# A change to a kernel

A Trainium2 kernel in raw Bass. Each change is traced through the code before it is run; then its result is given, and at the end why.

## The inputs

From the reference program:

~~~python
kernel_name = 'mk_vit_tower_postln_d1_tok_img768_r4_d5e3ba'
~~~

The reference program's inputs, by name, type and shape:

~~~text
x: float32 [64, 3, 96, 96]
L0_tok_W: float32 [192, 768]
L0_tok_b: float32 [192]
L0_attn_w_qkv: float32 [192, 576]
L0_attn_w_proj: float32 [192, 192]
L0_attn_b_proj: float32 [192]
L0_attn_temperature: float32 [12, 1, 1]
L0_ffn_input_ids: int32 [1, 512]
L0_ffn_gate_w: float32 [192, 8]
L0_ffn_gate_bias: float32 [8]
L0_ffn_w1: float32 [8, 192, 768]
L0_ffn_w2: float32 [8, 768, 192]
L0_ffn_w3: float32 [8, 192, 768]
L0_ffn_w1s: float32 [192, 768]
L0_ffn_w2s: float32 [768, 192]
L0_ffn_w3s: float32 [192, 768]
~~~

## The kernel

This version passes the check below. Parts that the changes do not touch are left out, as marked.

~~~python
from contextlib import ExitStack
import numpy as np
import concourse.bass as bass
from concourse import mybir
ALU = mybir.AluOpType
ACT = mybir.ActivationFunctionType
AX = mybir.AxisListType
F32 = mybir.dt.float32
F16 = mybir.dt.float16
I32 = mybir.dt.int32
IMAGES, CHAN, SIDE, PATCH = 64, 3, 96, 16
GRID = SIDE // PATCH
N = GRID * GRID
TOKENS = IMAGES * N
D_IN = CHAN * PATCH * PATCH
C = 192
KI = D_IN // 128
HC = C // 2
HEADS, HD = 12, 16
HH = 3
TRIPLES = HEADS // HH
RT = 64 + HH * HD
ROWS = HH * N
G = 8
GT = G * N
GROUPS = IMAGES // G
TM = 96
GTILES = GT // TM
E, I = 8, 768
IC = I // 128
XT = 128
SHT = TOKENS // XT
RTILES = (2 * TOKENS + E * (XT - 1)) // XT
ALLT = SHT + RTILES
SH1 = 12
SCALE = HD ** -0.5
EPS = 1e-5
LIMIT = 10.0
SILU_LIMIT = LIMIT / (1.0 + float(np.exp(-LIMIT)))
BIG = 1e30
C1 = 128
C2 = C - C1
UPW = 2 * I
DNW = IC * C
STW = 2 * UPW + DNW
TAIL, MAIN, DOWN = 0, UPW, 2 * UPW
MAIN_LO, DOWN_LO = STW, STW + UPW
WF = STW + UPW + DNW
XS = 1024.0
HS = 256.0
WS = 2.0 ** 14
SILU_S, CLIP_HI, CLIP_LO, H_S, Y_S = range(5)
NSC = 5
ROUTE_G = 20
ROUTE_GS = 9
HX = 4 * C1
DX = HX + 16
HW = DX // 2
ROW_ID, ROW_W = HX // 2, HX // 2 + 1
def _columns(fields):
    at, out = 0, {}
    for name, width in fields:
        out[name] = (at, at + width)
        at += width
    return out, at
PAR, PAR_W = _columns([
    ("wtok", KI * C), ("wq", 2 * 2 * RT), ("wk", 2 * 2 * RT), ("wv", 2 * C), ("wproj", 2 * C),
    ("btok", 2), ("bproj", 2), ("wgate", 2 * E), ("temp", TRIPLES), ("gbias", E)])
TOK_W = PAR["wtok"][1]
WARM = 16
FLIGHT = 6
SLOTS = [(a, min(a + 6, RTILES)) for a in range(0, RTILES, 6)]
CON, CON_W = _columns([
    ("ident", 128), ("before", XT), ("eye", N), ("qmask", HH), ("omask", HH), ("rank8", E),
    ("rowid", SHT), ("padid", 1), ("steps", SHT), ("tileno", RTILES), ("upto", E * E), ("below", E * E)])
def build_program(nc, xT, params, consts, w_all, out, xbuf, dbuf, rbuf):
    ctx = ExitStack()
    def sb(name, shape, dt=F32):
        return ctx.enter_context(nc.sbuf_tensor(name, shape, dt))
    def sem(name):
        return ctx.enter_context(nc.semaphore(name))
    with ctx:
        W16 = sb("W16", [128, (E + 1) * WF], F16)
        stage = sb("stage", [128, STW])
        mains = stage[:, MAIN:STW], W16[:, E * WF:(E + 1) * WF].bitcast(F32)[:, 0:UPW + DNW]
        par = sb("par", [128, PAR_W])
        con = sb("con", [128, CON_W])
        wsq = sb("wsq", [128, 2])
        wstat = sb("wstat", [128, 4])
        wscale = sb("wscale", [128, 1])
        rscale = sb("rscale", [128, E + 1])
        shc = sb("shc", [128, NSC])
        tile_w = sb("tile_w", [1, RTILES], I32)
        sct = sb("sct", [128, NSC, RTILES])
        ones = sb("ones", [128, 128])
        mhalf = sb("mhalf", [128, 3 * E])
        phalf = sb("phalf", [TM, GTILES * E])
# ... lines 98 to 105 left out
        wgt = sb("wgt", [XT, 2, SHT])
        slot_raw = sb("slot", [XT, RTILES * 2])
        slot_ys = sb("slot_ys", [XT, RTILES])
        fnm = sb("fnm", [128, SHT])
        fstats = sb("fstats", [128, SHT, 6])
# ... lines 111 to 113 left out
        A_SIZES = [("xin", (128, KI, GT)), ("hT", (HC, 2, G, 64)), ("qblk", (RT, 2, G, ROWS)), ("kT", (RT, 2, 2, GT)),
# ... lines 115 to 120 left out
        B_FROM = sum(int(np.prod(dict(A_SIZES)[n][1:])) for n in ("xin", "hT", "qblk", "kT"))
        F_SIZES = [("xT16", 4 * XT), ("hhT1", I), ("sg", I), ("hhT0", I), ("up", I), ("hsp0", I), ("yy", 2 * C)]
        H_FROM = sum(n for _, n in F_SIZES)
        arena = sb("arena", [128, max(arena_w + HW, H_FROM + SHT * (HW + C))])
        def view(v, shape):
            if len(shape) == 1:
                return v
            names = [f"d{i}" for i in range(len(shape))]
            return v.rearrange(f"p ({' '.join(names)}) -> p {' '.join(names)}", **dict(zip(names, shape)))
        a_at, at = {}, 0
        A = {}
# ... lines 132 to 139 left out
        S, PT = [A["S0"], A["S1"]], [A["PT0"], A["PT1"]]
        smax, ssum, h1g, stats, mv, veps, rstd, ntemp = (A[n] for n in ("smax", "ssum", "h1g", "stats", "mv", "veps",
                                                                        "rstd", "ntemp"))
        def over(name, offset, shape, dt=F32):
            n = int(np.prod(shape)) * (2 if dt == F16 else 4) // 4
            v = arena[:, a_at[name] + offset:a_at[name] + offset + n]
            return view(v.bitcast(F16) if dt == F16 else v, shape)
        f_at = dict(zip([n for n, _ in F_SIZES], np.cumsum([0] + [n for _, n in F_SIZES]).tolist()))
        def front(name, shape, dt=F32):
            at = f_at[name]
            v = arena[:, at:at + dict(F_SIZES)[name]]
            return view(v.bitcast(F16) if dt == F16 else v, shape)
        PSP = 1536
# ... lines 153 to 165 left out
        EARLY = 3
        x16 = view(W16[:, E * WF + 2 * (UPW + DNW):(E + 1) * WF], (EARLY, HX))
        x32 = view(arena[:, f_at["hhT1"]:f_at["hhT1"] + EARLY * C], (EARLY, C))
        slot = view(slot_raw[:, :], (RTILES, 2))
        assert WF == SHT * C * 2
        fin = view(W16[:, WF:2 * WF].bitcast(F32), (SHT, C))
        SE = SHT * E
        def routing(at, *shape):
            return view(par[:, at:at + int(np.prod(shape))], shape)
        R3 = routing(0, SHT, 3, E)
        own_at = 3 * SE
        small_at = 9 * SE
        assert small_at + 3 * RTILES + 2 * SHT + 5 * E <= PSP and RTILES * E <= 3 * SE
        bank = [ctx.enter_context(nc.psum_tensor(f"bank{i}", [128, 512], F32)) for i in range(8)]
        wtotal = bank[5][:, 500:501]
# ... lines 181 to 183 left out
        def P(name):
            a, b = PAR[name]
            return par[:, a:b]
        def K(name):
            a, b = CON[name]
            return con[:, a:b]
# ... lines 190 to 267 left out
        s_x32 = sem("early_rows_in")
        s_x16h = sem("early_rows_hi")
        s_x16 = sem("early_rows_split")
        s_h16h = sem("rows_hi")
        s_h16 = sem("rows_split")
        s_sl = [sem(f"slots_in{c}") for c in range(len(SLOTS))]
        s_hhi = sem("h_hi")
        s_hlo = sem("h_lo")
        s_yd = sem("y_done")
        s_y = [sem(f"y_read{b}") for b in range(2)]
        s_yo = [sem(f"y_out{i}") for i in range(2)]
        s_shc = sem("shared_scales")
        s_wy = sem("slot_scales")
        s_ao = sem("shared_rows_out")
        s_f = [sem(f"chosen_rows_in{i}") for i in range(3)]
        s_fa = sem("rows_added")
        s_fnm = sem("final_mean_rstd")
        s_fst = sem("final_stats")
        s_fag = sem("final_mean_var")
        s_fv = sem("final_var")
        s_fr = sem("final_rstd")
        s_fn = sem("final_rows")
        s_fnl = sem("last_final_rows")
        s_fo = sem("output_stored")
        def wait_apart(eng, signal, count):
            count = count if isinstance(count, int) else eng.compute_val(count)
            eng.wait_ge(s_par, 32)
            eng.wait_ge(signal, count)
        def first(i):
            return isinstance(i, int) and i == 0
        def x_landed(i, b):
            return (i - b) * 8 + 16
        def tiles_from(eng, lo, hi, body):
            if lo % 2:
                body(lo, 1)
                lo += 1
            if (hi - lo) // 2 > 0:
                with eng.Fori(0, (hi - lo) // 2) as it:
                    body(it * 2 + lo, 0)
                    body(it * 2 + (lo + 1), 1)
            if (hi - lo) % 2:
                body(hi - 1, 0)
        def fours_from(eng, lo, hi, body):
            if lo % 2:
                body(lo, 1)
                lo += 1
            if hi - lo >= 4:
                with eng.Fori(0, (hi - lo) // 4) as it:
                    for k in range(4):
                        body(it * 4 + (lo + k), k % 2)
            for i in range(hi - (hi - lo) % 4, hi):
                body(i, i % 2)
        def landed(scatters, m):
            return 16 * len(range(m, scatters, FLIGHT))
        def total(q):
            return fin if q < 2 else acc
        def y_done(i):
            return i - i % 2 + 4
        SH2 = SH1 + RTILES
        ZPART = RTILES // (GROUPS - 2)
        BATCHES = [(0, 6), (6, 12), (12, 18)]
        LATE = SHT - 2
        FUSED = SHT - 4
        NORMS = [(0, 6), (6, 12), (12, LATE), (LATE, SHT)]
        RUNS = [(0, 0, 9), (0, 9, SHT), (1, 0, 9), (1, 9, SHT)]
        EMBED_AFTER = (1, 2, 4, 5, 6, 7)
        ROUTER_AFTER = (4, 5, 7)
        STRAIGHT = SH1
        block = ctx.enter_context(nc.Block())
        @block.sync
        def _(sp):
            def load_group(g):
                sp.dma_start(xin, xT[:, :, bass.ds(g * GT, GT)].rearrange("c p n -> p c n")).then_inc(s_xin, 16)
            def load_main(e, odd):
                sp.dma_start(mains[odd], w_all[bass.ds(e, 1), :, MAIN:STW]
                             .rearrange("o p n -> p (o n)")).then_inc(s_wmain[odd], 16)
            def load_tail(e):
                sp.dma_start(stage[:, TAIL:MAIN], w_all[bass.ds(e, 1), :, TAIL:MAIN]
                             .rearrange("o p n -> p (o n)")).then_inc(s_wtail, 16)
            def zero_rows(tile, tiles):
                sp.dma_start(dbuf[bass.ds(tile * XT, tiles * XT), :].rearrange("(t p) n -> p t n", p=128),
                             zero.rearrange("p (o n) -> p o n", o=1).to_broadcast([128, tiles, HW])
                             ).then_inc(s_zfill, 16)
            def zero_spare():
                sp.dma_start(xbuf[TOKENS:TOKENS + XT, :], zero[:, 0:C]).then_inc(s_zfill, 16)
            def store_group(g):
                sp.wait_ge(s_h1, g * GTILES + GTILES)
                sp.dma_start(xbuf[bass.ds(g * GT, GT), :].rearrange("(t p) n -> p t n", p=TM),
                             h1g).then_inc(s_h1o, 16)
            def store_choice(g):
                sp.wait_ge(s_rc, g + 1)
                sp.dma_start(rbuf[bass.ds(g * GT, GT), :].rearrange("(t p) n -> p t n", p=TM),
                             rout[:, :, :, :].rearrange("p t w e -> p t (w e)")).then_inc(s_rco, 16)
            sp.dma_start(par[:, 0:TOK_W], params[:, 0:TOK_W]).then_inc(s_wtok, 16)
            load_group(0)
            sp.dma_start(par[:, TOK_W:PAR_W], params[:, TOK_W:PAR_W]).then_inc(s_par, 16)
            sp.dma_start(con[:, :], consts).then_inc(s_par, 16)
            load_main(0, 0)
            load_tail(0)
            sp.wait_ge(s_tok, 2)
            load_group(1)
            load_main(1, 1)
            sp.wait_ge(s_pad, 1)
            zero_rows(ZPART * (GROUPS - 2), RTILES - ZPART * (GROUPS - 2))
            zero_spare()
            def group(g, odd, load=True, choice=True, store=True, main=True):
                if load:
                    sp.wait_ge(s_tok, g * 2 + 4)
                    load_group(g + 2)
                wait_apart(sp, s_wlo, g * 2 + 1)
                load_tail(g + 1)
                if main:
                    wait_apart(sp, s_wlo, g * 2 + 2)
                    load_main(g + 2, odd)
                if choice:
                    zero_rows((g - 1) * ZPART, ZPART)
                    store_choice(g - 1)
                if store:
                    store_group(g)
            group(0, 0, choice=False)
            with sp.Fori(0, 2) as it:
                group(it * 2 + 1, 1)
                group(it * 2 + 2, 0)
            group(5, 1)
            sp.wait_ge(s_tok, 2 * GROUPS)
# ... lines 393 to 395 left out
            def turn_x(n, b, rows):
                if not (isinstance(n, int) and n < 2):
                    wait_apart(sp, s_ud, n * 4 - 4)
                sp.dma_start_transpose(xT16[:, b].rearrange("p z c n -> p (z c) n"), rows).then_inc(s_xl[b], 16)
            def shared_rows(n):
                if isinstance(n, int):
                    return x16[:, n, :] if n < EARLY else h16[:, n, 0:HX]
                return h16_raw.bitcast(F16)[:, bass.ds(n * DX, HX)]
            def turn_h(i, b):
                if not (isinstance(i, int) and i < 2):
                    wait_apart(sp, s_yd, i - 1)
                wait_apart(sp, s_hlo, i * 2 + 2)
                sp.dma_start_transpose(hhT[b].rearrange("p q z c n -> p (q z c) n"),
                                       hsp[b].rearrange("p q z n -> p (q z n)")).then_inc(s_hT16[b], 16)
            def load_h1(q):
                lo, hi = BATCHES[q]
                sp.dma_start(h1[:, lo:hi, :], xbuf[lo * XT:hi * XT, :].rearrange("(k p) n -> p k n", p=XT)
                             ).then_inc(s_h1in[q], 16)
# ... lines 414 to 445 left out
            def next_x(skipped):
                def body(n, b):
                    turn_x(n, b, shared_rows(n - skipped))
                    turn_h(n - 2, b)
                return body
            def load_slots(t, b):
                turn_x(t + SH1, b, dbuf[bass.ds(t * XT, XT), 0:HX // 2].bitcast(F16))
            def next_slots(n, b):
                load_slots(n - SH1, b)
                turn_h(n - 2, b)
# ... lines 456 to 461 left out
            tiles_from(sp, SH1 + 1, SH2, next_slots)
            tiles_from(sp, SH2, ALLT, next_x(RTILES))
            for i in range(ALLT - 2, ALLT):
                turn_h(i, i % 2)
# ... lines 466 to 474 left out
        def _(pe):
            def embed(g, mt):
                def wait():
                    if mt == 0:
                        pe.wait_ge(s_xin, g * 16 + 16)
                    if not first(g):
                        pe.wait_ge(s_v, g * 2)
                def chunk(c):
                    if c == 0:
                        wait()
                    m = pe.matmul(bank[mt][0:HC, 0:GT], wtok[:, c, mt * HC:(mt + 1) * HC], xin[:, c, :],
                                  start=(c == 0), stop=(c == KI - 1))
                    if c == KI - 1:
                        m.then_inc(s_tok, 1)
# ... lines 489 to 530 left out
            def probsT(g, h):
                wait_apart(pe, s_pn[h], g + 1)
                for pair in range(2):
                    for j in range(2):
                        for tp in range(2):
                            at = ((j * 2 + tp) * 2 + pair) * 2
                            src = S[h][:, at:at + 2, :].rearrange("p r m -> p (r m)")
                            m = pe.transpose(bank[2 + pair][:, (tp * 2 + j) * ROWS:(tp * 2 + j + 1) * ROWS],
                                             src, ident[0:ROWS, 0:ROWS])
                    m.then_inc(s_T, 1)
# ... lines 541 to 573 left out
            def router_T(g, b0=2):
                pe.wait_ge(s_h1, g * GTILES + GTILES)
                for t in range(GTILES):
                    for c in range(2):
                        at = ((t % 2) * 2 + c) * TM
                        m = pe.transpose(bank[b0 + t // 2][0:HC, at:at + TM],
                                         h1g[:, t, c * HC:(c + 1) * HC], ident[0:TM, 0:TM])
                    if t > 0:
                        m.then_inc(s_hTd, 1)
            def router_tile(g, t, o, scores_read):
                if t == 0:
                    pe.wait_ge(s_h1T, g * 2 + 2)
                    if scores_read is not None:
                        pe.wait_ge(s_sm, scores_read)
                for c in range(2):
                    m = pe.matmul(o[:, t * E:(t + 1) * E], h1T[:, t, c, :], wgate[0:HC, c, :],
                                  start=(c == 0), stop=(c == 1))
                if t == GTILES - 1:
                    m.then_inc(s_lg, 1)
            def weights_sum(e, o):
                pe.wait_ge(s_wm, e * 2 + 2)
                for part in range(2):
                    m = pe.matmul(o, ones[:, :], wsq[:, part:part + 1], start=(part == 0), stop=(part == 1),
                                  skip_group_check=True)
                m.then_inc(s_wM, 1)
# ... lines 599 to 624 left out
            def D(i, b, off):
                pe.wait_ge(s_hT16[b], (i - b) * 8 + 16)
                pe.wait_ge(s_y[b], i - b + 2)
                for ic in range(IC):
                    for z, (lo, at) in enumerate(((0, DOWN), (0, DOWN_LO), (1, DOWN))):
                        m = pe.matmul(bank[6 + b][:, 0:C], hhT[b][:, ic // 3, lo, ic % 3, :], W16[:, bass.ds(off + at + ic * C, C)],
                                      start=(ic == 0 and z == 0), stop=(ic == IC - 1 and z == 2))
                m.then_inc(s_yd, 1)
            def shared(i):
                return 0
            def expert_of(i):
                return pe.value_load(tile_w[0:1, bass.ds(i - SH1, 1)], min_val=0, max_val=E * WF)
            def step(i, b, prev, cur):
                cur = cur(i)
                U(i, b, cur)
                if not (isinstance(i, int) and i < 2):
                    D(i - 2, b, prev(i - 2))
# ... lines 642 to 700 left out
        def _(act):
            AC = nc.scalar
            def hT_out(g, parts=(0, 1)):
                if not first(g) and 0 in parts:
                    act.wait_ge(s_h0b, g)
                for mt in parts:
                    act.wait_ge(s_tok, g * 2 + mt + 1)
                    AC.activation(hT[:, mt, :, 0:N], bank[mt][0:HC, 0:GT].rearrange("p (b n) -> p b n", b=G),
                                  ACT.Identity, bias=P("btok")[0:HC, mt:mt + 1]).then_inc(s_hT, 1)
            def q_out(g):
                for tp in range(2):
                    act.wait_ge(s_qk, g * 4 + 1 + tp)
                    for hh in range(HH):
                        m = AC.activation(qblk[:, tp].rearrange("p b (h n) -> p h b n", h=HH)[:, hh],
                                          bank[tp][0:RT, 0:GT].rearrange("p (b n) -> p b n", b=G), ACT.Copy,
                                          scale=K("qmask")[0:RT, hh:hh + 1])
                    m.then_inc(s_q, 1)
            def k_out(g):
                for tp in range(2):
                    act.wait_ge(s_qk, g * 4 + 3 + tp)
                    for j, (lo, hi) in enumerate(((0, 64), (64, RT))):
                        AC.copy(kT[lo:hi, tp, j, :], bank[6 + tp][lo:hi, 0:GT]).then_inc(s_k, 1)
            def v_out(g):
                for half in range(2):
                    act.wait_ge(s_vd, g * 2 + half + 1)
                    AC.copy(vv[:, half * 2:half * 2 + 2, :],
                            bank[half][:, 0:2 * C].rearrange("p (a n) -> p a n", a=2)).then_inc(s_v, 1)
            def exps(g, h):
                act.wait_ge(s_sub, g * 2 + h + 1)
                AC.activation(S[h][:, :, 0:N], S[h][:, :, 0:N], ACT.Exp).then_inc(s_ex, 1)
            def probsT_out(g, h):
                for pair in range(2):
                    act.wait_ge(s_T, g * 4 + h * 2 + pair + 1)
                    AC.copy(PT[h][:, pair, :], bank[2 + pair][:, 0:TRIPLES * ROWS]).then_inc(s_PT, 1)
            def h1T_out(g, b0=2):
                act.wait_ge(s_hTd, g * 2 + 1)
                AC.copy(h1T[:, 0:2, :, :], bank[b0][0:HC, 0:4 * TM]
                        .rearrange("p (t c n) -> p t c n", t=2, c=2)).then_inc(s_h1T, 1)
                act.wait_ge(s_hTd, g * 2 + 2)
                AC.copy(h1T[:, 2, :, :], bank[b0 + 1][0:HC, 0:2 * TM]
                        .rearrange("p (c n) -> p c n", c=2)).then_inc(s_h1T, 1)
            def logits_out(g, src=logits):
                act.wait_ge(s_lg, g + 1)
                if not first(g):
                    act.wait_ge(s_rc, g)
                AC.activation(rl[:, 1, :], src, ACT.Abs).then_inc(s_ra, 1)
                AC.copy(rl[:, 0, :], src).then_inc(s_lgr, 1)
                act.wait_ge(s_ra, g * 3 + 1)
                AC.activation(rl[:, 2, :], rl[:, 1, :], ACT.Exp, scale=-1.0).then_inc(s_ra, 1)
            def softplus_ln(g):
                act.wait_ge(s_ra, g * 3 + 2)
                AC.activation(rl[:, 3, :], rl[:, 2, :], ACT.Ln, bias=ones[0:TM, 0:1]).then_inc(s_ra, 1)
            def weights_hi(e, odd, parts=(0, 1)):
                wait_apart(act, s_ws, e + 1)
                for part in parts:
                    a, b, staged = ((MAIN, STW, mains[odd]), (TAIL, MAIN, stage[:, TAIL:MAIN]))[part]
                    AC.activation(W16[:, bass.ds(e * WF + a, b - a)], staged, ACT.Copy,
                                  scale=wscale[:, 0:1]).then_inc(s_whi, 1)
# ... lines 759 to 769 left out
            def early_hi():
                act.wait_ge(s_x32, 16)
                AC.activation(x16[:, :, 0:C], x32, ACT.Copy, scale=XS)
                AC.activation(x16[:, :, C:2 * C1], x32[:, :, C1:C], ACT.Copy, scale=XS).then_inc(s_x16h, 1)
            def rows_hi(q):
                lo, hi = BATCHES[q]
                act.wait_ge(s_h1in[q], 16)
                AC.activation(h16[:, lo:hi, 0:C], h1[:, lo:hi, :], ACT.Copy, scale=XS)
                AC.activation(h16[:, lo:hi, C:2 * C1], h1[:, lo:hi, C1:C], ACT.Copy, scale=XS).then_inc(s_h16h, 1)
# ... lines 779 to 803 left out
            def scale(i, c):
                if isinstance(i, int) and (i < SH1 or i >= SH2):
                    return shc[:, c:c + 1]
                return sct[:, c, bass.ds(i - SH1, 1)]
            def silu(i, col):
                for n in range(2):
                    if not first(i):
                        act.wait_ge(s_h, i * 2 + n - 1)
                    wait_apart(act, s_ud, n + 1 if first(i) else i * 4 + 2 * n + 1)
                    AC.activation(sg[:, n * (I // 2):(n + 1) * (I // 2)], bank[n][:, 0:I // 2], ACT.Silu,
                                  scale=col).then_inc(s_sg, 1)
            def h_hi(i, b, col):
                for q in range(2):
                    if not (isinstance(i, int) and i < 2):
                        act.wait_ge(s_hT16[b], (i - b) * 8)
                    wait_apart(act, s_h, i * 2 + q + 1)
                    AC.activation(hsp[b][:, q, 0, :], up[:, q * (I // 2):(q + 1) * (I // 2)], ACT.Copy,
                                  scale=col).then_inc(s_hhi, 1)
            def y_out(i, b, reused=True):
                if reused:
                    act.wait_ge(s_yo[b], (i - (SH1 + b)) * 8)
                act.wait_ge(s_wy, i - (SH1 - 1))
                wait_apart(act, s_yd, i + 1)
                AC.activation(yy[:, b, :], bank[6 + b][:, 0:C], ACT.Copy,
                              scale=slot_ys[:, bass.ds(i - SH1, 1)]).then_inc(s_y[b], 2)
            def final_norm(q):
                lo, hi = NORMS[q]
                rows = total(q)
                act.wait_ge(s_fnm, q + 1)
                for k in range(lo, hi):
                    m = AC.activation(rows[:, k, :], rows[:, k, :], ACT.Identity, scale=frs[:, k:k + 1],
                                      bias=fnm[:, k:k + 1])
                m.then_inc(s_fn, 1)
            def step(i, b, cur):
                silu(i, scale(i, SILU_S) if cur else shc[:, SILU_S:SILU_S + 1])
                h_hi(i, b, scale(i, H_S) if cur else shc[:, H_S:H_S + 1])
            act.wait_ge(s_par, 32)
            act.wait_ge(s_zero, 1)
            hT_out(0)
            q_out(0)
            k_out(0)
            v_out(0)
            weights_squares(0, 0)
            group(0, 0, start=True)
            group(1, 1)
            with act.Fori(0, 2) as it:
                group(it * 2 + 2, 0)
                group(it * 2 + 3, 1)
            group(6, 0)
            group(GROUPS - 1, 1, last=True)
            act.wait_ge(s_shc, 1)
            act.wait_ge(s_h0b, GROUPS)
            silu(0, shc[:, SILU_S:SILU_S + 1])
            AC.activation(table[:, 0:1], ones[:, 0:1], ACT.Exp)
            weights_squares(E, 0, (1,))
            h1T_out(GROUPS - 1, 4)
            weights_squares(E, 0, (0,))
            logits_out(GROUPS - 1, logits_last)
            softplus_ln(GROUPS - 1)
            AC.activation(table[:, 1:2], ones[:, 0:1], ACT.Sqrt)
            h_hi(0, 0, shc[:, H_S:H_S + 1])
            act.wait_ge(s_rg, (GROUPS - 1) * ROUTE_G + ROUTE_GS)
            AC.activation(rl[:, 9, :], rl[:, 6, :], ACT.Sqrt).then_inc(s_sq, 1)
            silu(1, shc[:, SILU_S:SILU_S + 1])
            rows_hi(0)
            weights_hi(E, 0)
            h_hi(1, 1, shc[:, H_S:H_S + 1])
            rows_hi(1)
            silu(2, shc[:, SILU_S:SILU_S + 1])
            h_hi(2, 0, shc[:, H_S:H_S + 1])
            rows_hi(2)
            tiles_from(act, 3, SH1, lambda i, b: step(i, b, False))
            def shared_out(lo, hi):
                for k in (hi - 2, hi - 1):
                    act.wait_ge(s_y[k % 2], y_done(k))
                AC.dma_start(xbuf[lo * XT:hi * XT, :].rearrange("(k p) n -> p k n", p=XT),
                             acc[:, lo:hi, :]).then_inc(s_ao, 16)
            act.wait_ge(s_pos, 2)
            for i in range(SH1, SH1 + 4):
                step(i, i % 2, True)
                if i == SH1:
                    shared_out(0, SH1 // 2)
                if i >= SH1 + 2:
                    y_out(i - 2, i % 2, reused=False)
                if i == SH1 + 2:
                    shared_out(SH1 // 2, SH1)
            def routed(i, b):
                step(i, b, True)
                y_out(i - 2, b)
            tiles_from(act, SH1 + 4, SH2, routed)
            for i in (SH2, SH2 + 1):
                step(i, i % 2, False)
                y_out(i - 2, i % 2)
            tiles_from(act, SH2 + 2, ALLT - 1, lambda i, b: step(i, b, False))
            step(ALLT - 1, (ALLT - 1) % 2, False)
            for q in range(len(NORMS) - 1):
                final_norm(q)
        @block.vector
        def _(dve):
            V = nc.vector
            def mask_max(g, h):
                dve.wait_ge(s_S, g * 2 + h + 1)
                s = S[h][:, :, 0:N]
                by_bank = s.rearrange("p (j t b) m -> p t b j m", j=2, t=2)
                for tp in range(2):
                    m = V.tensor_tensor(by_bank[:, tp],
                                        bank[4 + 2 * h + tp][0:ROWS, 0:8 * N].rearrange("p (b j m) -> p b j m", b=4, j=2),
                                        tmask[:, :, tp, :].rearrange("p j (o m) -> p o j m", o=1)
                                        .to_broadcast([ROWS, 4, 2, N]), ALU.mult)
                m.then_inc(s_sm, 1)
                dve.wait_ge(s_sm, g * 2 + h + 1)
                V.tensor_reduce(smax[:, h, :], s, AX.X, ALU.max).then_inc(s_mx, 1)
                dve.wait_ge(s_mx, g * 2 + h + 1)
                V.tensor_tensor(s, s, smax[:, h, :].rearrange("p (s o) -> p s o", o=1).to_broadcast([ROWS, 16, N]),
                                ALU.subtract).then_inc(s_sub, 1)
            def normalise(g, h):
                dve.wait_ge(s_sr, g * 2 + h + 1)
                p = S[h][:, :, 0:N]
                V.tensor_tensor(p, p, ssum[:, h, :].rearrange("p (s o) -> p s o", o=1).to_broadcast([ROWS, 16, N]),
                                ALU.mult).then_inc(s_pn[h], 1)
            def sums(g, h):
                dve.wait_ge(s_ex, g * 2 + h + 1)
                V.tensor_reduce(ssum[:, h, :], S[h][:, :, 0:N], AX.X, ALU.add).then_inc(s_su, 1)
                dve.wait_ge(s_su, g * 2 + h + 1)
                V.reciprocal(ssum[:, h, :], ssum[:, h, :]).then_inc(s_sr, 1)
            def heads_out(g, h, between=lambda: None):
                for r in range(2):
                    dve.wait_ge(s_O, g * 4 + h * 2 + r + 1)
                for k in range(HH):
                    for r in range(2):
                        src = bank[4 + r][0:RT, 0:4 * ROWS].rearrange("p (t a x) -> p t a x", t=2, a=2)[:, :, :, k * N:(k + 1) * N]
                        at = (h * 4 + r * 2) * N
                        dst = oT[:, :, at:at + 2 * N].rearrange("p t (a n) -> p t a n", a=2)
                        msk = K("omask")[0:RT, k:k + 1]
                        if k == 0:
                            V.tensor_scalar(dst, src, msk, None, ALU.mult).then_inc(s_ext, 1)
                        else:
                            dve.wait_ge(s_ext, g * 8 + h * 4 + (k - 1) * 2 + r + 1)
                            V.scalar_tensor_tensor(out=dst, in0=src, scalar=msk, in1=dst, op0=ALU.mult,
                                                   op1=ALU.add).then_inc(s_ext if k < HH - 1 else s_oT, 1)
                        between()
            def norm(g, between):
                for t in range(GTILES):
                    dve.wait_ge(s_pj, g * GTILES + min(2 * (t // 2) + 2, GTILES))
                    V.bn_stats(stats[:, t, :], bank[6 + t // 2][0:TM, (t % 2) * C:(t % 2 + 1) * C]).then_inc(s_st, 1)
                    between()
                for t in range(GTILES):
                    wait_apart(dve, s_st, g * GTILES + t + 1)
# ... lines 952 to 963 left out
            def split_lo(out, src, done):
                for at, a in ((2 * C1, 0), (2 * C1 + C, C1)):
                    m = V.scalar_tensor_tensor(out=out[:, :, at:at + C - a], in0=src[:, :, a:C], scalar=XS,
                                               in1=out[:, :, a:C], op0=ALU.mult, op1=ALU.subtract)
                m.then_inc(done, 1)
            def early_lo():
                dve.wait_ge(s_x16h, 1)
                split_lo(x16, x32, s_x16)
            def rows_lo(q):
                lo, hi = BATCHES[q]
                dve.wait_ge(s_h16h, q + 1)
                split_lo(h16[:, lo:hi], h1[:, lo:hi], s_h16)
# ... lines 976 to 990 left out
                def before():
                    dve.wait_ge(s_rg, g * ROUTE_G + n[0])
                def step(ins):
                    n[0] += 1
                    ins.then_inc(s_rg, 1)
# ... lines 996 to 1066 left out
                dve.wait_ge(s_wst, e * 4 + 4)
                V.tensor_scalar(wscale[:, 0:1], wstat[:, 3:4], WS, None, ALU.mult).then_inc(s_ws, 1)
            def weights_lo_main(e, odd):
                dve.wait_ge(s_whi, e * 2 + 1)
                V.scalar_tensor_tensor(out=W16[:, bass.ds(e * WF + STW, UPW + DNW)], in0=mains[odd],
                                       scalar=wscale[:, 0:1], in1=W16[:, bass.ds(e * WF + MAIN, UPW + DNW)],
                                       op0=ALU.mult, op1=ALU.subtract).then_inc(s_wlo, 1)
            def weights_lo_tail(e):
                dve.wait_ge(s_whi, e * 2 + 2)
                tail = W16[C2:128, bass.ds(e * WF + TAIL, UPW)]
                V.scalar_tensor_tensor(out=tail, in0=stage[C2:128, TAIL:MAIN], scalar=wscale[C2:128, 0:1], in1=tail,
                                       op0=ALU.mult, op1=ALU.subtract).then_inc(s_wlo, 1)
            def scale_columns(cols, r, q, done):
                V.tensor_scalar(cols(SILU_S), r, 1.0 / (XS * WS), None, ALU.mult)
                V.tensor_scalar(cols(CLIP_HI), q, LIMIT * XS * WS, None, ALU.mult)
                V.tensor_scalar(cols(CLIP_LO), q, -LIMIT * XS * WS, None, ALU.mult)
                V.tensor_scalar(cols(H_S), r, HS / (XS * WS), None, ALU.mult)
                V.tensor_scalar(cols(Y_S), r, 1.0 / (HS * WS), None, ALU.mult).then_inc(done, 1)
            def group(g, odd, start=False, last=False):
                steps = iter(()) if start else choice(g - 1)
                def between(count=1):
                    for _ in range(count):
                        next(steps, None)
                mask_max(g, 0)
                weights_scale(g, wtotal)
                sums(g, 0)
                mask_max(g, 1)
                sums(g, 1)
                normalise(g, 1)
                if last:
                    early_lo()
                heads_out(g, 0)
                weights_lo_tail(g)
                between(9)
                heads_out(g, 1)
                weights_lo_main(g, odd)
                norm(g, between)
                between(ROUTE_G)
            def scale(i, c):
                return sct[:, c, bass.ds(i - SH1, 1)]
            def h_lo(i, b, col):
                for q in range(2):
                    dve.wait_ge(s_hhi, i * 2 + q + 1)
                    V.scalar_tensor_tensor(out=hsp[b][:, q, 1, :], in0=up[:, q * (I // 2):(q + 1) * (I // 2)], scalar=col,
                                           in1=hsp[b][:, q, 0, :], op0=ALU.mult, op1=ALU.subtract).then_inc(s_hlo, 1)
            def up_h(i, hi, lo):
                for n in range(2):
                    part = slice(n * (I // 2), (n + 1) * (I // 2))
                    if not first(i):
                        dve.wait_ge(s_hlo, i * 2 + n - 1)
                    dve.wait_ge(s_ud, n + 3 if first(i) else i * 4 + 2 * n + 2)
                    V.tensor_scalar(up[:, part], bank[2 + n][:, 0:I // 2], hi, lo, ALU.min, ALU.max).then_inc(s_up, 1)
                    dve.wait_ge(s_up, i * 2 + n + 1)
                    dve.wait_ge(s_sg, i * 2 + n + 1)
                    V.scalar_tensor_tensor(out=up[:, part], in0=sg[:, part], scalar=SILU_LIMIT, in1=up[:, part],
                                           op0=ALU.min, op1=ALU.mult).then_inc(s_h, 1)
            def y_add(i, t, chosen=False):
                b = i % 2
                row = acc[:, bass.ds(t, 1), :].rearrange("p o n -> p (o n)")
                if chosen:
                    dve.wait_ge(s_f[2], 16)
                dve.wait_ge(s_yd, i + 1)
                if chosen or t < SH1:
                    m = V.scalar_tensor_tensor(out=row, in0=bank[6 + b][:, 0:C], scalar=shc[:, Y_S:Y_S + 1],
                                               in1=fin[:, t, :] if chosen else row, op0=ALU.mult, op1=ALU.add)
                else:
                    m = V.tensor_scalar(row, bank[6 + b][:, 0:C], shc[:, Y_S:Y_S + 1], None, ALU.mult)
                m.then_inc(s_y[b], 2)
            def step(i, b, cur, aside=None):
                if aside:
                    aside()
                if cur:
                    up_h(i, scale(i, CLIP_HI), scale(i, CLIP_LO))
                else:
                    up_h(i, shc[:, CLIP_HI:CLIP_HI + 1], shc[:, CLIP_LO:CLIP_LO + 1])
                h_lo(i, b, scale(i, H_S) if cur else shc[:, H_S:H_S + 1])
            dve.wait_ge(s_par, 32)
            V.tensor_copy(before16[:, :], K("before"))
            V.tensor_scalar(ntemp, P("temp")[0:ROWS], -1.0, None, ALU.mult).then_inc(s_ntemp, 1)
            dve.wait_ge(s_ntemp, 1)
            for tp in range(2):
                for j in range(2):
                    t = 2 * tp + j
                    V.tensor_scalar(tmask[:, j, tp, :], K("eye")[0:ROWS], ntemp[:, t:t + 1], 1.0,
                                    ALU.mult, ALU.add).then_inc(s_ntemp, 1)
            dve.wait_ge(s_ntemp, 5)
            dve.wait_ge(s_zero, 1)
            group(0, 0, start=True)
            scale_columns(lambda c: shc[:, c:c + 1], wstat[:, 2:3], wstat[:, 3:4], s_shc)
            with dve.Fori(0, 3) as it:
                group(it * 2 + 1, 1)
                group(it * 2 + 2, 0)
            group(GROUPS - 1, 1, last=True)
            n = [0]
            def link(ins, wait=True):
                n[0] += 1
                ins.then_inc(s_route, 1)
                if wait:
                    dve.wait_ge(s_route, n[0])
            flat = lambda i: routing(3 * SE + i * SE, SE)
            cube = lambda i: routing(3 * SE + i * SE, SHT, E)
            over_k = lambda v: v.rearrange("p (o e) -> p o e", o=1).to_broadcast([XT, SHT, E])
            chosen = [R3[:, :, c, :] for c in range(2)]
            score = R3[:, :, 2, :]
            ends, nt, base = (routing(small_at + i * E, E) for i in range(3))
            posf = [routing(small_at + 3 * E + i * SHT, SHT) for i in range(2)]
            def both_choices():
                dve.wait_ge(s_rin, 32)
                dve.wait_ge(s_rlast, 16 * 5)
                V.tensor_tensor(both[:, :].rearrange("p (k e) -> p k e", k=SHT), chosen[0], chosen[1],
                                ALU.add).then_inc(s_both, 1)
            def positions():
                dve.wait_ge(s_cnt, 1)
                rows = routing(3 * SE, SHT + 1, E)
                V.tensor_copy(rows.rearrange("p k e -> p (k e)"), bank[7][:, 2 * XT:2 * XT + SE + E]).then_inc(s_y[1], 2)
                dve.wait_ge(s_y[1], 2)
                count = rows[:, SHT, :]
                ge, sq = cube(2).rearrange("p k e -> p (k e)").rearrange("p (e s) -> p e s", e=E), routing(3 * SE + 3 * SE, E, E)
                link(V.tensor_tensor(ge, count.rearrange("p (e o) -> p e o", o=1).to_broadcast([XT, E, SHT]),
                                     K("steps").rearrange("p (o s) -> p o s", o=1).to_broadcast([XT, E, SHT]), ALU.is_gt))
                link(V.tensor_reduce(nt, ge, AX.X, ALU.add))
                link(V.tensor_tensor(sq, nt.rearrange("p (o f) -> p o f", o=1).to_broadcast([XT, E, E]),
                                     K("below").rearrange("p (e f) -> p e f", e=E), ALU.mult))
                link(V.tensor_reduce(base, sq, AX.X, ALU.add))
                link(V.tensor_tensor(rows[:, 0:SHT, :], rows[:, 0:SHT, :], over_k(base), ALU.add))
                for c in range(2):
                    link(V.tensor_tensor(cube(2 + c), chosen[c], rows[:, 0:SHT, :], ALU.mult), wait=(c == 1))
                for c in range(2):
                    link(V.tensor_reduce(posf[c], cube(2 + c), AX.X, ALU.add), wait=(c == 1))
# ... lines 1196 to 1198 left out
            def tile_tables():
# ... lines 1200 to 1202 left out
                link(V.tensor_reduce(ends, sq, AX.X, ALU.add))
                own, hot = routing(own_at, RTILES, E), routing(own_at + RTILES * E, RTILES, E)
                idx, r, q = (routing(small_at + 3 * E + 2 * SHT + i * RTILES, RTILES) for i in range(3))
                over = lambda v: v.rearrange("p (o e) -> p o e", o=1).to_broadcast([XT, RTILES, E])
                per = lambda v: v.rearrange("p (t o) -> p t o", o=1).to_broadcast([XT, RTILES, E])
                link(V.tensor_tensor(own, over(ends), per(K("tileno")), ALU.is_le))
                link(V.tensor_reduce(idx, own, AX.X, ALU.add))
# ... lines 1210 to 1219 left out
            def weights_of_choices():
                for c in range(2):
                    link(V.tensor_tensor(cube(4), chosen[c], score, ALU.mult))
                    link(V.tensor_reduce(wgt[:, c, :], cube(4), AX.X, ALU.add))
                link(V.tensor_tensor(posf[0], wgt[:, 0, :], wgt[:, 1, :], ALU.add))
                link(V.tensor_scalar(posf[0], posf[0], 1e-6, None, ALU.max))
                link(V.reciprocal(posf[0], posf[0]))
                V.memset(h16_pad, 0.0).then_inc(s_y[0], 2)
                V.tensor_copy(h16_id, K("rowid"))
                V.tensor_tensor(h16_w, wgt[:, 0, :], posf[0], ALU.mult)
                V.tensor_tensor(wgt[:, 1, :], wgt[:, 1, :], posf[0], ALU.mult).then_inc(s_wgt, 1)
            CLIPS = shc[:, CLIP_HI:CLIP_HI + 1], shc[:, CLIP_LO:CLIP_LO + 1]
# ... lines 1232 to 1234 left out
            def choose(count):
                for _ in range(count):
                    next(steps, None)
# ... lines 1238 to 1264 left out
            def finish(q):
# ... lines 1266 to 1271 left out
                if q > 1:
                    for k in (hi - 2, hi - 1):
                        dve.wait_ge(s_y[(RTILES + k) % 2], y_done(RTILES + k))
                for k in range(lo, hi):
                    V.bn_stats(fstats[:, k, :], rows[:, k, :]).then_inc(s_fst, 1)
# ... lines 1277 to 1281 left out
            def mean_rstd(q):
                lo, hi = NORMS[q]
                dve.wait_ge(s_fr, q + 1)
                V.scalar_tensor_tensor(out=fnm[:, lo:hi], in0=fmv[:, lo:hi, 0], scalar=-1.0, in1=frs[:, lo:hi],
                                       op0=ALU.mult, op1=ALU.mult).then_inc(s_fnm, 1)
            def last_norm():
                lo, hi = NORMS[-1]
                dve.wait_ge(s_fr, len(NORMS))
                for k in range(lo, hi):
                    m = V.tensor_scalar(acc[:, k, :], acc[:, k, :], fmv[:, k, 0:1], frs[:, k:k + 1],
                                        ALU.subtract, ALU.mult)
                m.then_inc(s_fnl, 1)
            for i in range(SH2, ALLT):
                step(i, i % 2, False)
                if i > SH2 + 1:
                    y_add(i - 2, i - 2 - RTILES, chosen=(i - 2 - RTILES >= FUSED))
            finish(0)
            finish(1)
            mean_rstd(0)
            y_add(ALLT - 2, SHT - 2, chosen=True)
            finish(2)
            mean_rstd(1)
            y_add(ALLT - 1, SHT - 1, chosen=True)
            finish(3)
            mean_rstd(2)
            last_norm()
        @block.gpsimd
        def _(pool):
            PO = nc.gpsimd
# ... lines 1311 to 1314 left out
            m.then_inc(s_zero, 1)
            pool.wait_ge(s_zero, 1)
            pool.wait_ge(s_par, 32)
            PO.tensor_copy(zero.bitcast(I32)[:, ROW_ID:ROW_ID + 1], K("padid")).then_inc(s_pad, 1)
            def h0b_out(g):
                before = None if first(g) else pool.compute_val(g * GTILES)
                wait_apart(pool, s_hT, g * 2 + 2)
                if before is not None:
                    pool.wait_ge(s_pj, before)
                for mt in range(2):
                    for half in range(2):
# ... lines 1326 to 1330 left out
            def normalise(g, h):
                pool.wait_ge(s_sr, g * 2 + h + 1)
                s = S[h][:, :, 0:N]
                PO.tensor_tensor(s, s, ssum[:, h, :].rearrange("p (s o) -> p s o", o=1).to_broadcast([ROWS, 16, N]),
                                 ALU.mult).then_inc(s_pn[h], 1)
            def scores_sqrt(g):
                pool.wait_ge(s_rg, g * ROUTE_G + ROUTE_GS)
                if not first(g):
                    wait_apart(pool, s_rco, g * 16)
                PO.tensor_tensor(rout[:, :, 2, :], rl[:, 6, :].rearrange("p (t e) -> p t e", t=GTILES),
                                 phalf[:, :].rearrange("p (t e) -> p t e", t=GTILES), ALU.pow).then_inc(s_rs, 1)
            def group(g, start=False, last=False):
                normalise(g, 0)
                if not start:
                    scores_sqrt(g - 1)
                pool.wait_ge(s_var, g + 1)
                PO.tensor_tensor(rstd, veps, mhalf[0:TM, 0:GTILES], ALU.pow).then_inc(s_rstd, 1)
                if not last:
                    h0b_out(g + 1)
            h0b_out(0)
            group(0, start=True)
            group(1)
            with pool.Fori(2, GROUPS - 1) as g:
                group(g)
            group(GROUPS - 1, last=True)
            full, left = divmod((GROUPS - 1) * GT, XT)
            pool.wait_ge(s_rco, 16 * (GROUPS - 1))
            pool.wait_ge(s_tok, 2 * GROUPS)
            PO.dma_start(R3[:, 0:full].rearrange("p k w e -> p k (w e)"),
                         rbuf[0:full * XT, :].rearrange("(k p) n -> p k n", p=XT)).then_inc(s_rin, 16)
            PO.dma_start(R3[0:left, full].rearrange("p w e -> p (w e)"),
                         rbuf[full * XT:full * XT + left, :]).then_inc(s_rin, 16)
            pool.wait_ge(s_zfill, 16 * GROUPS)
            pool.wait_ge(s_wgt, 1)
            pool.wait_ge(s_pos, 1)
            def dispatch(r):
                c, lo, hi = RUNS[r]
                for k in range(lo, hi):
                    n = c * SHT + k
                    if n < SHT and n % 6 == 0:
                        pool.wait_ge(s_h16, n // 6 + 1)
                    if n >= FLIGHT:
                        pool.wait_ge(s_scat[n % FLIGHT], landed(n, n % FLIGHT))
                    PO.indirect_dma_start(dbuf[:, :], bass.IndirectOffsetOnAxis(ap=pos[:, c, k:k + 1], axis=0),
                                          h16_raw[:, k * HW:(k + 1) * HW], None).then_inc(s_scat[n % FLIGHT], 16)
            def second_choice(r):
                c, lo, hi = RUNS[r]
                for m in range(FLIGHT):
                    pool.wait_ge(s_scat[m], landed(c * SHT + hi, m))
                PO.tensor_copy(h16_w[:, lo:hi], wgt[:, 1, lo:hi]).then_inc(s_mark, 1)
                pool.wait_ge(s_mark, r + 1)
            dispatch(0)
            dispatch(1)
            second_choice(0)
            dispatch(2)
            second_choice(1)
            dispatch(3)
            def store_slots(t):
                if t > 0:
                    pool.wait_ge(s_yo[(t - 1) % 2], 16 * ((t - 1) // 2 + 1))
                pool.wait_ge(s_y[(SH1 + t) % 2], y_done(SH1 + t))
                if t == 0:
                    pool.wait_ge(s_ao, 32)
                PO.indirect_dma_start(xbuf[:, :], bass.IndirectOffsetOnAxis(ap=slot[:, t, 0:1].bitcast(I32), axis=0),
                                      yy[:, t % 2, :], None, compute_op=ALU.add).then_inc(s_yo[t % 2], 16)
            def load_slots(c):
                lo, hi = SLOTS[c]
                PO.dma_start(slot[:, lo:hi, :], dbuf[lo * XT:hi * XT, ROW_ID:ROW_W + 1]
                             .rearrange("(t p) n -> p t n", p=XT)).then_inc(s_sl[c], 16)
            def slot_scales(c):
                lo, hi = SLOTS[c]
                pool.wait_ge(s_sl[c], 16)
                PO.tensor_tensor(slot_ys[:, lo:hi], slot[:, lo:hi, 1], sct[:, Y_S, lo:hi], ALU.mult).then_inc(s_wy, hi - lo)
            for m in range(FLIGHT):
                pool.wait_ge(s_scat[m], landed(2 * SHT, m))
            load_slots(0)
            load_slots(1)
            pool.wait_ge(s_pos, 2)
            slot_scales(0)
            for t in range(RTILES):
                if t % 6 == 2:
                    if t // 6 + 2 < len(SLOTS):
                        load_slots(t // 6 + 2)
                    if t // 6 + 1 < len(SLOTS):
                        slot_scales(t // 6 + 1)
                store_slots(t)
            def load_chosen(q):
                lo, hi = BATCHES[q]
                PO.dma_start(fin[:, lo:hi, :], xbuf[lo * XT:hi * XT, :].rearrange("(k p) n -> p k n", p=XT)
                             ).then_inc(s_f[q], 16)
            def add_chosen(lo, hi):
                PO.tensor_tensor(acc[:, lo:hi, :], acc[:, lo:hi, :], fin[:, lo:hi, :], ALU.add).then_inc(s_fa, 1)
            def final_rstd(q):
                lo, hi = NORMS[q]
                pool.wait_ge(s_fv, q + 1)
                PO.tensor_tensor(frs[:, lo:hi], fve[:, lo:hi], mhalf[:, 0:hi - lo], ALU.pow).then_inc(s_fr, 1)
            for b in range(2):
                pool.wait_ge(s_yo[b], 16 * ((RTILES + 1 - b) // 2))
            load_chosen(2)
            load_chosen(0)
            for k in range(BATCHES[2][0], FUSED):
                pool.wait_ge(s_y[(RTILES + k) % 2], y_done(RTILES + k))
            pool.wait_ge(s_f[2], 16)
            add_chosen(BATCHES[2][0], FUSED)
            load_chosen(1)
            for q in range(len(NORMS)):
                final_rstd(q)
def _pack(columns, width, rows, fields):
    out = np.zeros((rows, width), np.float32)
    for name, v in fields.items():
        a, b = columns[name]
        out[:v.shape[0], a:b] = v.reshape(v.shape[0], b - a)
    return out
def _triples(w):
    w = w.reshape(*w.shape[:-1], 2, 2, HH * HD)
    out = np.zeros((*w.shape[:-3], 2, RT), np.float32)
    out[..., 0:48] = w[..., 0, :]
    out[..., 64:112] = w[..., 1, :]
    return out
def _chunks(w, p):
    return np.moveaxis(w.reshape(-1, p, *w.shape[1:]), 0, 1)
def kernel(x, L0_tok_W, L0_tok_b, L0_attn_w_qkv, L0_attn_w_proj, L0_attn_b_proj, L0_attn_temperature,
           L0_ffn_input_ids, L0_ffn_gate_w, L0_ffn_gate_bias, L0_ffn_w1, L0_ffn_w2, L0_ffn_w3, L0_ffn_w1s,
           L0_ffn_w2s, L0_ffn_w3s):
    import concourse.bacc as bacc
    from concourse.bass_utils import run_bass_kernel_spmd
    f = lambda a: np.asarray(a)
    images = f(x).reshape(IMAGES // 4, 2, 2, CHAN, SIDE, SIDE).swapaxes(1, 2)
    patches = images.reshape(IMAGES, CHAN, GRID, PATCH, GRID, PATCH).transpose(1, 3, 5, 0, 2, 4)
    qkv = f(L0_attn_w_qkv)
    params = _pack(PAR, PAR_W, 128, {
        "wtok": _chunks(f(L0_tok_W).T, 128),
        "wq": _chunks(_triples(qkv[:, 0:C]), HC),
        "wk": _chunks(_triples(qkv[:, C:2 * C]), HC),
        "wv": _chunks(qkv[:, 2 * C:], HC),
        "wproj": np.moveaxis(_triples(f(L0_attn_w_proj).T), 0, 2).transpose(1, 0, 2),
        "btok": _chunks(f(L0_tok_b), HC),
        "bproj": _chunks(f(L0_attn_b_proj), HC),
        "wgate": _chunks(f(L0_ffn_gate_w), HC),
        "temp": np.repeat(f(L0_attn_temperature).reshape(TRIPLES, HH).T, N, axis=0),
        "gbias": np.broadcast_to(f(L0_ffn_gate_bias), (128, E)),
    })
    head_of_row = np.full(RT, -1)
    for j in range(2):
        head_of_row[64 * j:64 * j + 48] = np.arange(48) // HD
    own = (head_of_row[:, None] == np.arange(HH)).astype(np.float32)
    consts = _pack(CON, CON_W, 128, {
        "ident": np.eye(128, dtype=np.float32),
        "before": np.triu(np.ones((XT, XT), np.float32), 1),
        "eye": np.tile(np.eye(N, dtype=np.float32), (HH, 1)),
        "qmask": own * np.float32(SCALE),
        "omask": own,
        "rowid": np.arange(SHT, dtype=np.float32)[None, :] * XT + np.arange(XT, dtype=np.float32)[:, None],
        "padid": TOKENS + np.arange(XT, dtype=np.float32)[:, None],
        "rank8": np.broadcast_to(np.arange(E, 0, -1, dtype=np.float32), (128, E)),
        "steps": np.broadcast_to(np.arange(SHT, dtype=np.float32) * XT, (128, SHT)),
        "tileno": np.broadcast_to(np.arange(RTILES, dtype=np.float32), (128, RTILES)),
        "upto": np.broadcast_to(np.tril(np.ones((E, E), np.float32)).reshape(-1), (128, E * E)),
        "below": np.broadcast_to(np.tril(np.full((E, E), XT, np.float32), -1).reshape(-1), (128, E * E)),
    })
    w1 = np.concatenate([f(L0_ffn_w1s)[None], f(L0_ffn_w1)])
    w3 = np.concatenate([f(L0_ffn_w3s)[None], f(L0_ffn_w3)])
    w2 = np.concatenate([f(L0_ffn_w2s)[None], f(L0_ffn_w2)])
    w_up = np.concatenate([w1, w3], 2)
# ... lines 1495 to 1501 left out
    aps = {n: nc.dram_tensor(n, a.shape, F32, kind="ExternalInput").ap() for n, a in arrays.items()}
    out = nc.dram_tensor("out", (TOKENS, C), F32, kind="ExternalOutput").ap()
    rows = RTILES * XT
    xbuf = nc.dram_tensor("xbuf", (TOKENS + XT, C), F32, kind="Internal").ap()
    dbuf = nc.dram_tensor("dbuf", (rows, HW), F32, kind="Internal").ap()
    rbuf = nc.dram_tensor("rbuf", (TOKENS, 3 * E), F32, kind="Internal").ap()
# ... lines 1508 to 1511 left out
~~~

## The check

Each version is built for the chip and then run in the instruction-level simulator with its race detector on. The run must end, and the outputs must be finite and agree with the reference within bounds. A version can fail by a data race, a semaphore race, a deadlock, NaN or inf, wrong values, a read of memory that it has not written, or a refusal by the build. The simulator fills memory that was never written with NaN and refuses most reads of bytes that still belong to an earlier tile.

## Change 1, to the kernel above

~~~diff
--- before.py
+++ after.py
@@ -32,7 +32,8 @@
 SHT = TOKENS // XT
 RTILES = (2 * TOKENS + E * (XT - 1)) // XT
 ALLT = SHT + RTILES
-SH1 = 12
+SH1 = 14
+SUMS = 12
 SCALE = HD ** -0.5
 EPS = 1e-5
 LIMIT = 10.0
@@ -327,7 +328,7 @@
         ZPART = RTILES // (GROUPS - 2)
         BATCHES = [(0, 6), (6, 12), (12, 18)]
         LATE = SHT - 2
-        FUSED = SHT - 4
+        FUSED = SHT - 2
         NORMS = [(0, 6), (6, 12), (12, LATE), (LATE, SHT)]
         RUNS = [(0, 0, 9), (0, 9, SHT), (1, 0, 9), (1, 9, SHT)]
         EMBED_AFTER = (1, 2, 4, 5, 6, 7)
@@ -882,11 +883,11 @@
             for i in range(SH1, SH1 + 4):
                 step(i, i % 2, True)
                 if i == SH1:
-                    shared_out(0, SH1 // 2)
+                    shared_out(0, SUMS // 2)
                 if i >= SH1 + 2:
                     y_out(i - 2, i % 2, reused=False)
                 if i == SH1 + 2:
-                    shared_out(SH1 // 2, SH1)
+                    shared_out(SUMS // 2, SUMS)
             def routed(i, b):
                 step(i, b, True)
                 y_out(i - 2, b)
@@ -1126,7 +1127,7 @@
                 if chosen:
                     dve.wait_ge(s_f[2], 16)
                 dve.wait_ge(s_yd, i + 1)
-                if chosen or t < SH1:
+                if chosen or t < SUMS:
                     m = V.scalar_tensor_tensor(out=row, in0=bank[6 + b][:, 0:C], scalar=shc[:, Y_S:Y_S + 1],
                                                in1=fin[:, t, :] if chosen else row, op0=ALU.mult, op1=ALU.add)
                 else:
@@ -1428,8 +1429,8 @@
                 pool.wait_ge(s_yo[b], 16 * ((RTILES + 1 - b) // 2))
             load_chosen(2)
             load_chosen(0)
-            for k in range(BATCHES[2][0], FUSED):
-                pool.wait_ge(s_y[(RTILES + k) % 2], y_done(RTILES + k))
+            for k in range(BATCHES[2][0], SH1):
+                pool.wait_ge(s_y[k % 2], y_done(k))
             pool.wait_ge(s_f[2], 16)
             add_chosen(BATCHES[2][0], FUSED)
             load_chosen(1)
~~~

### Trace

1. The diff, hunk by hunk.
 - Constants: `SH1` goes from 12 to 14, and `SUMS = 12` is new. `SH1` feeds `SH2`, the `sct` and `slot_ys` indices, and the tile ranges of every engine.
 - `FUSED` goes from `SHT - 4` to `SHT - 2`. It selects which `acc` rows go through `add_chosen` and which through `y_add(..., chosen=True)`.
 - ScalarE `shared_out`: its bounds now come from `SUMS`. It touches `acc`, `xbuf` and `s_ao`.
 - VectorE `y_add`: the in-place sum now holds for `t < SUMS`.
 - Pool: the waits before `add_chosen` become `range(BATCHES[2][0], SH1)` on `s_y[k % 2], y_done(k)`.

2. Numbers. `TOKENS` = 64*36 = 2304 and `SHT` = 18. `RTILES` = (4608 + 1016)//128 = 43 and `ALLT` = 61. Before the change, `SH1` = 12, `SH2` = 55 and `FUSED` = 14. After it, `SH1` = 14, `SH2` = 57 and `FUSED` = 16. Shared tiles 0..13 now come first and cover token blocks 0..13. Routed tiles are 14..56. Shared tiles 57..60 cover token blocks 14..17, by `i - RTILES`. Parity is kept, because 12 and 14 are both even.

3. `shared_out`. `shared_out(0, 6)` at i = 14 waits for tiles 4 and 5. `shared_out(6, 12)` at i = 16 waits for tiles 10 and 11: `s_y[0] >= y_done(10)` = 14 and `s_y[1] >= y_done(11)` = 14. Two increments of 16 reach `s_ao` = 32, which `store_slots(0)` awaits. Blocks 12..17 of `xbuf` keep the stored h1 rows and receive the routed additions, so their shared part has to be added later. The arithmetic split is consistent.

4. `y_out` and its semaphores. For i = 16 in `routed`'s predecessor loop, `y_out(14, 0, reused=False)` waits `s_wy >= 14 - 13` = 1 and uses `slot_ys` column 0. At i = 18, `y_out(16, 0)` waits `s_yo[0] >= (16 - 14)*8` = 16, the first scatter's completion. The last is `y_out(56, 0)`, with column 42 of 43. It waits `s_wy >= 43`, and the seven `slot_scales` widths total 43. `store_slots(42)` waits `s_y[0] >= y_done(56)` = 60. These indices all move with `SH1`, and they close on these lines.

5. `y_add` for blocks 12 and 13. With `t < SUMS` false they take `V.tensor_scalar(row, bank[6 + b][:, 0:C], ...)`, which writes `acc[12]` and `acc[13]` without adding the old row. The operands are PSUM in and fp32 SBUF out on VectorE, which is legal. The calls for these early tiles lie in left-out lines, so their placement is not guessed at.

6. Is h16 ready for shared tiles 12 and 13, which now run early? `shared_rows(n)` reads `h16[:, n, 0:HX]`, from batch 2 (blocks 12..17), signalled by the third `s_h16`. The sync lines holding the matching wait are left out. This stays undecided and carries no weight.

7. The tail on VectorE. The loop `for i in range(SH2, ALLT)` runs i = 57..60 with `if i > SH2 + 1`. At i = 59 it calls `y_add(57, 14, chosen=(14 >= 16))`, which is not chosen. At i = 60 it calls `y_add(58, 15, chosen=False)`. Both write `acc[14]` and `acc[15]` by `tensor_scalar`, with s_y increments of 2. After the loop, tiles 59 and 60 handle blocks 16 and 17 with `chosen=True`. So blocks 14 and 15 need Pool's addition of `fin`, and blocks 12 and 13 need it too.

8. What Pool adds. `add_chosen(BATCHES[2][0], FUSED)` is `add_chosen(12, 16)`. It reads and writes `acc[:, 12:16, :]`, including rows 14 and 15. Which waits stand before it? The new loop is `for k in range(12, 14)`. k = 12 waits `s_y[0] >= y_done(12)` = 16, and k = 13 waits `s_y[1] >= 13 - 1 + 4` = 16. Those cover tiles 12 and 13 only. The removed loop form used `RTILES + k`. With the new `FUSED` it would have reached k = 14 and 15, that is tiles 57 and 58, with thresholds `y_done(57)` = 60 on `s_y[1]` and `y_done(58)` = 62 on `s_y[0]`.

9. Could an older Pool wait cover tiles 57 and 58? `store_slots(42)` gives `s_y[0] >= 60`, and `store_slots(41)` gives `s_y[1] >= y_done(55)` = 58. Tile 57 lifts `s_y[1]` to 60 and tile 58 lifts `s_y[0]` to 62. Both are one increment beyond what Pool has seen. The `s_yo` waits need 16*22 and 16*21 increments, which are Pool's own scatters of tiles up to 56. `s_f[2]` is Pool's own load. None of these depends on the two VectorE writes.

10. Could the order run the other way, with VectorE waiting for Pool? `y_add` waits on `s_f[2]` only under `if chosen`, which is false for blocks 14 and 15. Its other wait is `s_yd >= 58` or `>= 59`, from TensorE. TensorE's tile-57 `D` waits `s_y[1] >= 58`, met by ScalarE's `y_out(55)`, not by Pool's addition. An ordering from addition to write would in any case lose the addend. Program order on Pool and VectorE says nothing across engines: the Trainium skill's overview describes engines as independent processors synchronised only through semaphores.

11. Does time hide it? After tile 56's `y_out`, Pool still has a scatter and the load of `fin` to complete, so VectorE may well have finished rows 14 and 15. That is likely timing, with no edge behind it. The pair is a VectorE write and a Pool read-modify-write of the same SBUF bytes, without a wait. `finish(2)` waits for blocks 14 and 15 by `y_done(RTILES + k)`, but on VectorE, after the fact; it gives Pool nothing.

12. `fin` overlay. `fin` is the second expert area of W16. The tail tiles use offset 0 of `shared(i)`, and the loads follow the final `s_yo` waits. No new overlap arises there.

13. Weighing. The certain fault is the unordered access to `acc[:, 14:16, :]` between `y_add(57, 14)` / `y_add(58, 15)` and `add_chosen(12, 16)`. All the Pool lines between the loads and the addition are printed. The counts elsewhere shift consistently, so no deadlock follows from printed lines. Wrong values would appear only if Pool actually overtook VectorE, whereas the missing edge exists on every schedule. The readiness of h16 for tiles 12 and 13 remains unseen. The forecast is a data race reported by the detector.

Verdict before the run: it fails with a data race (chance of passing: 4 in 100).

### Result

The version failed with a data race.

~~~text
RaceCondition: Single-core race (core 0)
READ(arena) without proper synchronization with prior op WRITE(arena) which is DVE instruction #959, but this READ is only synchronized with DVE instructions through #950.
Prior Instruction I-5242 : DVE TensorScalarPtr out=[dt.float32@arena_set+12176:[[12986, 128], [1, 192]]] in=[dt.float32@bank7_set:[[512, 128], [1, 192]], dt.float32@shc_set+4:[[5, 128], [1, 1]]] op0=AluOpType.mult reverse0=False op1=AluOpType.bypass reverse1=False apply_transpose=False is_tensor_scalar_addr=False is_scalar_tensor_tensor=False is_tensor_tensor_scan=False negate_second_output=False  update:S[y_read1]+=2
Current Instruction I-5856 :  PL TensorTensor wait:S[chosen_rows_in2]>=16 out=[dt.float32@arena_set+11792:[[12986, 128], [1, 768]]] in=[dt.float32@arena_set+11792:[[12986, 128], [1, 768]], dt.float32@W16_set+5760:[[31104, 128], [1, 768]]] op=AluOpType.add  update:S[rows_added]++1
~~~

## Trying a fix

Steps 8 and 13 found it. The unsynchronised write, DVE #959, starts at arena+12176, which is 384 elements or two rows past 11792: `acc[14]`, from bank7 (tile 57). Pool must wait for tiles 57 and 58; those later counts also imply the waits on tiles 12 and 13.

~~~diff
--- before.py
+++ after.py
@@ -1430,6 +1430,6 @@
             load_chosen(2)
             load_chosen(0)
-            for k in range(BATCHES[2][0], SH1):
-                pool.wait_ge(s_y[k % 2], y_done(k))
+            for k in range(SH1, FUSED):
+                pool.wait_ge(s_y[(RTILES + k) % 2], y_done(RTILES + k))
             pool.wait_ge(s_f[2], 16)
             add_chosen(BATCHES[2][0], FUSED)
~~~

The loop now waits for `s_y[1]` at 60 and `s_y[0]` at 62, so all four rows are written before Pool adds. VectorE reaches tiles 57 and 58 without needing Pool's addition, and `y_add` of tile 59 needs only the load issued earlier, so no cycle appears in printed lines. The remaining risk is a fault hidden behind this stop, in the left-out parts of `finish` or the output stores; it looks small. Chance of passing: 90 in 100.

The patched version passed the check.

The patched version passed, so the two counts give the order the detector lacked; it was not run on a chip. The patch cures the fault and keeps the whole rearrangement. It replaces the direct waits on tiles 12 and 13, which the higher counts imply, and holds the addition of all four blocks until tiles 57 and 58. The risk that the forecast put in `finish` and the stores rested on left-out lines; this check met no fault there. The try said that `y_add` of tile 59 needs only the load, which is too narrow. It also waits for `s_yd` at 60, and `mean_rstd(0)` before it on VectorE waits for `s_fr`, which Pool raises only after the addition. No cycle follows from these printed waits, because the last VectorE instructions that Pool's addition needs are `y_add` of tiles 57 and 58, which stand before `mean_rstd(0)`.

## Why change 1 failed

A read of bytes that another engine writes needs a wait that can be met only after that write. The rule shows in the message, and the Trainium skill's overview calls unsynchronised access to the same memory a real hazard. Before the change, Pool's loop awaited tiles 55 and 56, which wrote blocks 12 and 13, the whole range of the addition. On a chip, `fin` would be lost if Pool ran first; Pool's late position makes this likely rare (not run).

The trace in hindsight. The forecast was right. Step 8 decided it, and step 9 showed that the older waits stop one increment short.

Step 4 is false in "the seven `slot_scales` widths total 43": `range(0, 43, 6)` gives eight slots, seven of 6 and one of 1. The total of 43 holds.

Steps 5 and 6 left matters open that rest on left-out lines. The patched version settles them for this check: the early tiles 12 and 13 and their h16 rows needed no further repair. No run tested step 11's guess that VectorE has probably finished by then. The message names the block 14 write alone; block 15 lacked a wait in the same way, and the patched loop covers both.

To carry over. When tiles are moved between an early and a late phase and a combined read keeps spanning both, list the producing tile of every block in the read and check that a wait before the read, directly or through a chain of waits, covers each one's write.
